# A change to a kernel

A Trainium2 kernel in raw Bass. Each change is traced through the code before it is run; then its result is given, and at the end why.

## The inputs

From the reference program:

~~~python
kernel_name = 'mk_xattn_seq_d2_seqx_r8_8b004c'
~~~

The reference program's inputs, by name, type and shape:

~~~text
x: float32 [4, 256, 160]
ctx_2048: float32 [4, 1601, 256]
fside_Bx4x4_0: float32 [4, 4, 4]
fside_S_0: float32 [256]
L0_xattn_w_q: float32 [160, 160]
L0_xattn_w_k: float32 [256, 160]
L0_xattn_w_v: float32 [256, 160]
L0_xattn_w_k_ip: float32 [256, 160]
L0_xattn_w_v_ip: float32 [256, 160]
L0_xattn_w_out: float32 [160, 160]
L0_xattn_b_out: float32 [160]
L1_xattn_W_q: float32 [160, 160]
L1_xattn_W_k: float32 [256, 160]
L1_xattn_W_v: float32 [256, 160]
L1_xattn_W_k_ip: float32 [256, 160]
L1_xattn_W_v_ip: float32 [256, 160]
L1_xattn_W_out: float32 [160, 160]
L1_xattn_b_out: float32 [160]
~~~

## The kernel

This version passes the check below. Parts that the changes do not touch are left out, as marked.

~~~python
from contextlib import ExitStack
import numpy as np
import concourse.bass as bass
from concourse import mybir
F32 = mybir.dt.float32
BF16 = mybir.dt.bfloat16
F16 = mybir.dt.float16
U32 = mybir.dt.uint32
ALU = mybir.AluOpType
ACT = mybir.ActivationFunctionType
AX = mybir.AxisListType
P = 128
B, S, D, C = 4, 256, 160, 256
H, DH = 20, 8
TOK = 1601
IP = (8, 4)
TXT = (TOK - IP[0], TOK - IP[1])
NT = (TOK + P - 1) // P
NPAD = NT * P
NK = 1600
PAIRS = H // 2
# ... lines 22 to 28 stand in the diff
K_RUNS = ((0, 3), (3, 2), (5, 1))
SCALE = float(DH) ** -0.5
EPS = 1e-12
NEG = -10000.0
SEM_SCALE = 0.5
SHIFT = (0.0, 14 * float(np.log(2.0)) / SCALE)
KSEG = ((0, 0, 128, 0, 0), (1, 0, 32, 0, 16), (1, 32, 96, 1, 0), (2, 0, 64, 1, 12))
def build(nc, x, ctx_in, bbox, spatial, w, consts, out):
    top = ExitStack()
    with top:
        def sbuf(name, shape, dt, stack=top):
# ... lines 40 to 46 stand in the diff
        ps_v = top.enter_context(nc.psum_tensor("ps_v", [P, 512], F32))
# ... lines 48 to 60 stand in the diff
        )
        prepare(nc, K, banks, ctx_in, x, w, consts, KS, VS)
        queries(nc, K, 0, banks, w["wq"][0], QS[0])
        attend(nc, K, 0, KS[0], QS[0], VS[0], ps_x, ps_y, ps_t, ps_v, ps_n)
        close(nc, K, 0, banks, w, consts, bbox, spatial, None)
        queries(nc, K, 1, banks, w["wq"][1], QS[1])
        attend(nc, K, 1, KS[1], QS[1], VS[1], ps_x, ps_y, ps_t, ps_v, ps_n)
# ... lines 68 to 73 stand in the diff
            return st.enter_context(nc.sbuf_tensor(name, shape, dt))
        def sem(name):
            return st.enter_context(nc.semaphore(name))
        LAST = TOK - P * (NT - 1)
        TR, KI, KC = (NT + 1) // 2, 12, 400
        e32 = sbuf("e32", [P, NT, C], F32)
# ... lines 80 to 90 stand in the diff
        filled = [sem(f"filled_{n}") for n in range(8)]
        freed = [sem(f"freed_{n}") for n in range(8)]
# ... lines 93 to 98 stand in the diff
        with nc.Block() as block:
            @block.sync
            def _(sp):
                sp.dma_start(K["ident"][:], consts["ident"]).then_inc(const_in, 16)
                sp.dma_start(K["fold"][:], consts["fold"]).then_inc(const_in, 16)
                sp.wait_ge(init, 1)
                def load(b):
                    src = ctx_in[b] if isinstance(b, int) else ctx_in[bass.ds(b, 1)].rearrange("a t c -> (a t) c")
                    sp.dma_start(e32[:, 0:NT - 1, :], src[0:P * (NT - 1)].rearrange("(t p) c -> p t c", p=P)).then_inc(ctx_loaded, 16)
                    sp.dma_start(e32[0:LAST, NT - 1, :], src[P * (NT - 1):TOK]).then_inc(ctx_loaded, 16)
                def send(b):
                    for m, r0, rows, l, h0 in KSEG:
                        sp.wait_ge(k2_done, KI * b + 4 * (m + 1))
                        sp.wait_ge(init, 1)
                        for part in range(3):
                            dst = KS[l][h0:h0 + rows // DH, bass.ds(b, 1), part]
# ... lines 115 to 123 stand in the diff
                    sp.dma_start(wv[:, :, l * D:(l + 1) * D], w["wv"][l].rearrange("(c p) n -> p c n", p=P)).then_inc(weights_in, 16)
                sp.dma_start(K["xq"][:], x.rearrange("b (h p) c -> p (b h) c", p=P)).then_inc(const_in, 16)
                def turn(b):
                    sp.wait_ge(el_done, 2 * b)
                    sp.wait_ge(freed[TR - 1], fills(b - 1, TR - 1))
# ... lines 129 to 139 left out
            def _(pe):
                pe.wait_ge(const_in, 48)
                pe.wait_ge(weights_in, 64)
                def batch(b, first):
# ... lines 144 to 148 left out
                    for n in range(TR):
                        ps = bank(n)
                        for t in range(2 * n, min(2 * n + 2, NT)):
                            for c in range(2):
                                at = ((t % 2) * 2 + c) * P
# ... lines 154 to 157 left out
                    for n in range(KI):
                        m, kc = n // 4, n % 4
                        rows = min(P, 2 * D - m * P)
                        ps = bank(TR + n)
# ... lines 162 to 166 left out
                    for t in range(NT):
                        n = TR + KI + t
                        ps = bank(n)
# ... lines 170 to 176 left out
            def copy_transposed(eng, copy, b, n):
                nt = 2 if n < TR - 1 else 1
                eng.wait_ge(filled[n], fills(b, n))
# ... lines 180 to 185 stand in the diff
                    for n in (1, 3, 5):
                        copy_transposed(act, nc.scalar.copy, b, n)
                    if not first:
                        act.wait_ge(k_sent, 16 * 3 * len(KSEG) * b)
                    for n in range(KI):
                        m, kc = n // 4, n % 4
                        rows = min(P, 2 * D - m * P)
# ... lines 193 to 236 stand in the diff
                nc.gpsimd.memset(K["kb"][KROWS:KROWS + 2, :, 0:TXT[0]], 1.0).then_inc(pool_init, 1)
                pool.wait_ge(pool_init, 6)
                for b in range(1, B):
                    batch(b)
            @block.vector
            def _(dve):
# ... lines 243 to 248 stand in the diff
                dve.wait_ge(init, 4)
                def batch(b, first):
                    for n in (0, 2, 4, 6):
                        copy_transposed(dve, nc.vector.tensor_copy, b, n)
                    dve.wait_ge(freed[6], fills(b, 6))
                    ipd = K["ipT"][:, :, b, :] if isinstance(b, int) else K["ipT"][:, :, bass.ds(b, 1), :].rearrange("p c b n -> p c (b n)")
                    nc.vector.tensor_copy(ipd, ctxT[:, :, TOK - IP[0]:TOK]).then_inc(ip_done, 1)
                    if not first:
                        dve.wait_ge(filled[7], fills(b, 31) - 4)
                    nc.vector.tensor_copy(wv[:, :, 2 * D:2 * D + IP[1]], ctxT[:, :, TOK - IP[1]:TOK]).then_inc(ip_done, 1)
                    nc.vector.tensor_reduce(amax[:, 0:1], e32[:], AX.XY, ALU.max, apply_absolute_value=True).then_inc(amax_done, 1)
                    for n in range(KI):
                        m, kc = n // 4, n % 4
                        rows = min(P, 2 * D - m * P)
# ... lines 263 to 265 left out
                        r = rem[0:rows, n % 2, :]
                        dve.wait_ge(k0_done, KI * b + n + 1)
                        nc.vector.tensor_tensor(r, banks[(TR + n) % 8][0:rows, 0:KC], k0, ALU.subtract).then_inc(freed[(TR + n) % 8], 1)
                        dve.wait_ge(freed[(TR + n) % 8], fills(b, TR + n))
                        nc.vector.tensor_copy(k1, r).then_inc(k1_done, 1)
# ... lines 271 to 297 stand in the diff
def queries(nc, K, layer, banks, wq, QS):
    with ExitStack() as st:
        def sbuf(name, shape, dt):
            return st.enter_context(nc.sbuf_tensor(f"{name}_{layer}", shape, dt))
        def sem(name):
            return st.enter_context(nc.semaphore(f"{name}_{layer}"))
# ... lines 304 to 308 left out
        w_in, turned, xT_done, made, q_done = sem("w_in"), sem("turned"), sem("xT_done"), sem("made"), sem("q_done")
        cut = (sem("cut_0"), sem("cut_1"))
        sent = sem("sent")
        with nc.Block() as block:
            @block.sync
            def _(sp):
# ... lines 315 to 318 left out
                for m in range(2):
                    h0, nh = ((0, P // DH), (P // DH, R1 // DH))[m]
                    for j, part in enumerate(Q_PART):
                        dst = QS[h0:h0 + nh, j].rearrange("h d b q -> h d (b q)")
# ... lines 323 to 325 left out
            def _(pe):
# ... lines 327 to 332 left out
                for n in range(2):
                    for m, (c0, c1) in enumerate(((0, P), (P, D))):
                        ps = banks[4 + 2 * m + n][0:c1 - c0, :]
# ... lines 336 to 365 left out
def attend(nc, K, layer, KS, QS, VS, ps_x, ps_y, ps_t, ps_v, ps_n):
    with ExitStack() as st:
        def sbuf(name, shape, dt):
            return st.enter_context(nc.sbuf_tensor(f"{name}_{layer}", shape, dt))
        def sem(name):
            return st.enter_context(nc.semaphore(f"{name}_{layer}"))
# ... lines 372 to 384 stand in the diff
        shift = sbuf("shift", [P, 4], F32)
        mp = sbuf("mp", [P, 2, 4, 2], BF16)
        ready = sem("ready")
        kq_loaded = [sem(f"kq_loaded_{n}") for n in range(RING)]
        v_loaded = [sem(f"v_loaded_{n}") for n in range(2)]
        chunk_made, chunk_max = sem("chunk_made"), sem("chunk_max")
# ... lines 391 to 404 stand in the diff
        def uses(k, o, n):
            return (4 // n) * k + o // n + 1
        def steps(eng, step):
# ... lines 408 to 414 left out
        def has(k, o, d):
            return not isinstance(k, int) or 0 <= o + d < G
        with nc.Block() as block:
            @block.sync
            def _(sp):
                sp.wait_ge(ready, 2)
                def load(k, o):
                    s, n = 4 * k + o, o % RING
                    if not isinstance(s, int) or s >= RING:
                        sp.wait_ge(st_made, NT * (s - RING + 1))
                        sp.wait_ge(ready, 2)
                    for i in range(2):
                        for j, parts in K_RUNS:
                            src = KS[bass.ds(2 * (k + o // B) + i, 1), o % B, 0:parts, :, 0:NV].rearrange("h j d k -> (h j d) k")
                            r0 = 48 * i + DH * j
                            sp.dma_start(kb[r0:r0 + DH * parts, n, 0:NV], src).then_inc(kq_loaded[n], 16)
                        src = QS[bass.ds(2 * (k + o // B) + i, 1), :, :, o % B, :].rearrange("h j d q -> (h j d) q")
                        sp.dma_start(qb[48 * i:48 * i + 48, n, i * S:(i + 1) * S], src).then_inc(kq_loaded[n], 16)
# ... lines 433 to 442 stand in the diff
                        load_v(0, s - 1)
                with sp.Fori(1, G // 4, 1) as k:
                    for o in range(4):
# ... lines 446 to 449 left out
            def _(pe):
                pe.wait_ge(ready, 2)
                def scores(k, o, c):
# ... lines 453 to 455 left out
                    hh, e = c // 2, c % 2
# ... lines 457 to 459 left out
                    ps = (ps_x, ps_y)[c % 2]
# ... lines 461 to 466 left out
                def turn_max(k, o):
                    if not has(k, o, 1):
                        return
                    s = 4 * k + o
                    pe.wait_ge(m_parts, s + 2)
# ... lines 472 to 488 stand in the diff
                    if not has(k, o, 0):
                        return
# ... lines 491 to 504 stand in the diff
                        at_least(pe, acc_out, s - 1)
                        pe.wait_ge(v_loaded[n], 16 * uses(k, o - 1, 2))
                    pe.wait_ge(exp_done, NT * (s - 1) + tiles[-1] + 1)
# ... lines 508 to 538 stand in the diff
                        if t == 2:
                            turn_result(k, o)
                        if t in CHUNK_AT[layer]:
                            d, c = CHUNK_AT[layer][t]
                            scores(k, o + d - 1, c)
                        if t % 2 == 1:
# ... lines 545 to 582 stand in the diff
                            nc.scalar.activation(pe32[:, o % 2, t, :], ps_t[:, TURN(o, TILE_POS(t)), :], ACT.Exp, scale=SCALE).then_inc(exp_done, 1)
                            if layer and (t % 2 == 1 or t == NT - 1):
# ... lines 585 to 594 stand in the diff
            def _(pool):
                nc.gpsimd.memset(shift[:], SHIFT[layer]).then_inc(ready, 1)
                pool.wait_ge(ready, 2)
                def step(k, o):
                    if not has(k, o, 1):
# ... lines 600 to 602 left out
                    nc.gpsimd.tensor_tensor(mn[:, n], mm[:, n], shift[:], ALU.add).then_inc(m2, 1)
# ... lines 604 to 611 left out
            def _(dve):
# ... lines 613 to 615 left out
                def step(k, o):
                    s = 4 * k + o
                    def chunk(d, c):
# ... lines 619 to 625 left out
                        src = (ps_x, ps_y)[c % 2][:].rearrange("p a b -> p (a b)")[:, 0:w]
                        nc.vector.tensor_reduce(mx[:, (o + d) % 2, c:c + 1], src, AX.X, ALU.max).then_inc(chunk_max, 1)
                        if c == 7:
# ... lines 629 to 631 left out
                            nc.vector.tensor_reduce(mm[:, (o + d) % 2], mx[:, (o + d) % 2].rearrange("p (h e) -> p h e", e=2),
                                                    AX.X, ALU.max, negate=True).then_inc(m1, 1)
                    def low(n):
                        if not layer or not has(k, o, 0):
                            return
                        t0, t1 = 2 * n, min(2 * n + 2, NT)
# ... lines 638 to 643 stand in the diff
                        if t % 2 == 0 and t:
                            low(t // 2 - 1)
                    low(HALVES - 1)
                steps(dve, step)
def close(nc, K, layer, banks, w, consts, bbox, spatial, out):
    with ExitStack() as st:
        def sbuf(name, shape, dt):
            return st.enter_context(nc.sbuf_tensor(f"{name}_{layer}", shape, dt))
        def sem(name):
            return st.enter_context(nc.semaphore(f"{name}_{layer}"))
        n = IP[layer]
        W = H * n
        CH = ((0, P), (P, D))
# ... lines 657 to 671 left out
        rz = sbuf("rz", [P, G, NH, 2], F32)
# ... lines 673 to 681 left out
        centred, exp_done, prob_done = sem("centred"), sem("exp_done"), sem("prob_done")
# ... lines 683 to 701 left out
        with nc.Block() as block:
# ... lines 703 to 806 left out
            def _(dve):
                done = [0]
                def link(ins):
                    done[0] += 1
                    ins.then_inc(dve_step, 1)
                    dve.wait_ge(dve_step, done[0])
                vec = nc.vector
# ... lines 814 to 817 left out
                if layer:
                    vec.tensor_tensor(sq[:], K["ipT"][:, :, :, tok], K["ipT"][:, :, :, tok], ALU.mult).then_inc(sq_done, 1)
                dve.wait_ge(loaded, 16 * NLOAD)
                dve.wait_ge(kip_out, 2)
                for i in range(2):
                    rows = CH[i][1] - CH[i][0]
                    vec.tensor_tensor(bk[i][:], kip[i][:].unsqueeze(2).to_broadcast([rows, B, H, n]),
                                      mask_k[i][:].rearrange("p (h n) -> p h n", n=n).unsqueeze(1).to_broadcast([rows, B, H, n]),
                                      ALU.mult).then_inc(bk_done, 1)
                for b in range(B):
                    dve.wait_ge(bv_made, b + 1)
# ... lines 829 to 845 stand in the diff
                    link(vec.reciprocal(norm[:], norm[:]))
# ... lines 847 to 853 stand in the diff
                    for b in range(B):
                        e = extra[:, NH * b:NH * (b + 1)].rearrange("p u h n -> p (u h) n")
                        last = vec.tensor_tensor(e, e, ipn[:, b].unsqueeze(1).to_broadcast([P, NH * H, n]), ALU.mult)
                    link(last)
# ... lines 858 to 867 left out
                for u in range(U):
                    dve.wait_ge(sc_made, u + 1)
                    add = extra[:, u] if layer else extra[:, u].to_broadcast([P, H, n])
                    last = vec.scalar_tensor_tensor(out=sc[:, u].rearrange("p (h n) -> p h n", n=n),
                                                    in0=banks[u][:, 0:W].rearrange("p (h n) -> p h n", n=n), scalar=SCALE,
                                                    in1=add, op0=ALU.mult, op1=ALU.add)
                link(last)
                flat = sc[:].rearrange("p u (h n) -> p (u h) n", n=n)
# ... lines 876 to 886 stand in the diff
                link(vec.tensor_reduce(ssum[:], flat, AX.X, ALU.add))
                link(vec.reciprocal(ssum[:], ssum[:]))
                if layer:
                    s4 = ssum[:].rearrange("p (b h k) -> p b h k", b=B, h=NH)
                    link(vec.tensor_tensor(s4, s4, spat[:].unsqueeze(1).unsqueeze(3).to_broadcast([P, B, NH, H]), ALU.mult))
                vec.tensor_tensor(flat, flat, ssum[:].unsqueeze(2).to_broadcast([P, U * H, n]), ALU.mult).then_inc(prob_done, 1)
                for u in range(U):
                    dve.wait_ge(o_made, u + 1)
                    vec.tensor_tensor(both[:, u, :], banks[u][:, 0:D], text[:, u, :], ALU.add).then_inc(o_out, 1)
                dve.wait_ge(base_done, 1)
                for u in range(U):
                    dve.wait_ge(y_made, u + 1)
                    vec.tensor_tensor(K["xq"][:, u, :], banks[u][:, 0:D], base[:, u, :], ALU.add).then_inc(y_out, 1)
def kernel(**inputs):
# ... lines 901 to 905 left out
    def give(name, a):
        a = np.ascontiguousarray(a)
        arrays[f"in_{name}"] = a
# ... lines 909 to 919 stand in the diff
    grid = np.stack([gx[0:P], gy[0:P], gy[P:S]], axis=1)
    give("c_ident", np.eye(P, dtype=f))
    give("c_ones", np.ones((P, P), f))
    give("c_fold", fold)
# ... lines 924 to 931 left out
    w = dict(
        wq=a(("L0_xattn_w_q", "L1_xattn_W_q")), wk=a(("L0_xattn_w_k", "L1_xattn_W_k")),
        wv=a(("L0_xattn_w_v", "L1_xattn_W_v")), wk_ip=a(("L0_xattn_w_k_ip", "L1_xattn_W_k_ip")),
# ... lines 935 to 940 left out
~~~

## The check

Each version is built for the chip and then run in the instruction-level simulator with its race detector on. The run must end, and the outputs must be finite and agree with the reference within bounds. A version can fail by a data race, a semaphore race, a deadlock, NaN or inf, wrong values, a read of memory that it has not written, or a refusal by the build. The simulator fills memory that was never written with NaN and refuses most reads of bytes that still belong to an earlier tile.

## Change 1, to the kernel above

~~~diff
--- before.py
+++ after.py
@@ -22,7 +22,9 @@
 G = B * PAIRS
 NH = S // P
 U = B * NH
-VW = 13
+VW = (9, 13)
+AT = 14
+XW = AT + C + AT
 RING = 4
 KROWS = 96
 Q_PART = (0, 0, 0, 1, 1, 2)
@@ -40,7 +42,8 @@
             return stack.enter_context(nc.sbuf_tensor(name, shape, dt))
         KS = [nc.dram_tensor(f"k_parts_{l}", [H, B, 3, DH, NK], BF16).ap() for l in range(2)]
         QS = [nc.dram_tensor(f"q_parts_{l}", [H, 6, DH, B, S], BF16).ap() for l in range(2)]
-        VS = [nc.dram_tensor(f"v_cols_{l}", [PAIRS, B, P, NT * 2 * VW], F32).ap() for l in range(2)]
+        VS = [nc.dram_tensor("v_cols_0", [PAIRS, B, P, NT * 2 * VW[0]], F32).ap(),
+              nc.dram_tensor("v_cols_1", [PAIRS, B, P, 2 * NT * 2 * VW[1]], F16).ap()]
         ps_x = top.enter_context(nc.psum_tensor("ps_x", [P, 2, 512], F32))
         ps_y = top.enter_context(nc.psum_tensor("ps_y", [P, 2, 512], F32))
         ps_t = top.enter_context(nc.psum_tensor("ps_t", [P, 2, 512], F32))
@@ -48,13 +51,13 @@
         ps_n = top.enter_context(nc.psum_tensor("ps_n", [P, 512], F32))
         banks = [ps_x[:, 0], ps_x[:, 1], ps_y[:, 0], ps_y[:, 1], ps_t[:, 0], ps_t[:, 1], ps_v[:, :], ps_n[:, :]]
         K = dict(
-            ident=sbuf("ident", [P, P], F32), identb=sbuf("identb", [P, P], BF16), fold=sbuf("fold", [P, 2 * VW], F32),
+            ident=sbuf("ident", [P, P], F32), identb=sbuf("identb", [P, P], BF16), fold=sbuf("fold", [P, 2 * VW[0]], F32),
             xq=sbuf("xq", [P, U, D], F32),
             qT0=sbuf("qT0", [P, U * P], F32), qT1=sbuf("qT1", [D - P, U * P], F32),
             ipT=sbuf("ipT", [P, 2, B, IP[0]], F32),
-            eh=sbuf("eh", [P, B, NT, C], F16), el=sbuf("el", [P, B, NT, C], F16),
-            einv=sbuf("einv", [P, B], F32),
-            res=sbuf("res", [P, G, NH, 2 * VW], F32),
+            eh=sbuf("eh", [P, B, NT, XW], F16), el=sbuf("el", [P, B, NT, XW], F16),
+            inv=sbuf("inv", [P, 3, B], F32),
+            res=sbuf("res", [P, G * NH * 2 * VW[1]], F32),
             n2=sbuf("n2", [P, G, 4], F32),
             kb=sbuf("kb", [P, RING, NPAD], BF16),
             qb=sbuf("qb", [P, RING, 2 * S], BF16),
@@ -68,6 +71,8 @@
         close(nc, K, 1, banks, w, consts, bbox, spatial, out)
 CHUNK_AT = ({0: (1, 2), 2: (1, 3), 4: (1, 4), 5: (1, 5), 6: (1, 6), 8: (1, 7), 10: (2, 0), 12: (2, 1)},
             {0: (1, 1), 2: (1, 2), 3: (1, 3), 5: (1, 4), 6: (1, 5), 8: (1, 6), 9: (1, 7), 11: (2, 0)})
+def result_of(K, layer):
+    return K["res"][:, 0:G * NH * 2 * VW[layer]].rearrange("p (g h i v) -> p g h i v", g=G, h=NH, i=2)
 def prepare(nc, K, banks, ctx_in, x, w, consts, KS, VS):
     with ExitStack() as st:
         def sbuf(name, shape, dt):
@@ -80,11 +85,15 @@
         ctxT = sbuf("ctxT", [P, 2, NPAD], F32)
         kp = sbuf("kp", [P, 3, 3, NK], BF16)
         rem = sbuf("rem", [P, 2, KC], F32)
-        vaug = sbuf("vaug", [P, 2 * PAIRS, NT, 2, VW], F32)
+        vaug = sbuf("vaug", [P, PAIRS, NT, 2, VW[0]], F32)
+        vcut = sbuf("vcut", [P, PAIRS, 2, NT, 2, VW[1]], F16)
         wk = sbuf("wk", [P, 2, 2 * D], F32)
         wv = sbuf("wv", [P, 2, 2 * D + IP[1]], F32)
-        amax = sbuf("amax", [P, 2], F32)
-        ebits = sbuf("ebits", [P, 4], U32)
+        amax = sbuf("amax", [P, 4], F32)
+        expo = sbuf("expo", [P, 3], U32)
+        total = sbuf("total", [P, 3], U32)
+        field = sbuf("field", [P, 2, 3], U32)
+        scales = sbuf("scales", [P, 3], U32)
         const_in, weights_in, init = sem("const_in"), sem("weights_in"), sem("init")
         pool_init = sem("pool_init")
         ctx_loaded = sem("ctx_loaded")
@@ -93,6 +102,7 @@
         ip_done, k0_done, k1_done, k2_done = sem("ip_done"), sem("k0_done"), sem("k1_done"), sem("k2_done")
         v_sent, k_sent = sem("v_sent"), sem("k_sent")
         amax_done, amax_all, bits = sem("amax_done"), sem("amax_all"), sem("bits")
+        vh_done = sem("vh_done")
         eh_done, el_done = sem("eh_done"), sem("el_done")
         def fills(b, n):
             return 4 * b + n // 8 + 1
@@ -115,9 +125,8 @@
                             sp.dma_start(dst, kp[r0:r0 + rows, m, part, :]).then_inc(k_sent, 16)
                     sp.wait_ge(freed[7], fills(b, 31))
                     sp.wait_ge(init, 1)
-                    for l in range(2):
-                        dst = VS[l][:, bass.ds(b, 1)].rearrange("g b p n -> p b g n")
-                        sp.dma_start(dst, vaug[:, l * PAIRS:(l + 1) * PAIRS].rearrange("p g t i n -> p g (t i n)")).then_inc(v_sent, 16)
+                    for l, v in ((0, vaug[:].rearrange("p g t i n -> p g (t i n)")), (1, vcut[:].rearrange("p g c t i n -> p g (c t i n)"))):
+                        sp.dma_start(VS[l][:, bass.ds(b, 1)].rearrange("g b p n -> p b g n"), v).then_inc(v_sent, 16)
                 load(0)
                 for l in range(2):
                     sp.dma_start(wk[:, :, l * D:(l + 1) * D], w["wk"][l].rearrange("(c p) n -> p c n", p=P)).then_inc(weights_in, 16)
@@ -180,6 +189,15 @@
                 src = banks[n][:, 0:nt * 2 * P].rearrange("p (t c q) -> p c t q", t=nt, c=2)
                 dst = ctxT[:, :, 2 * n * P:(2 * n + nt) * P].rearrange("p c (t q) -> p c t q", t=nt)
                 copy(dst, src).then_inc(freed[n], 1)
+            def context_part(part, rows, b, t0, t1):
+                if isinstance(b, int):
+                    return part[0:rows, b, t0:t1, AT:AT + C]
+                return part[0:rows, bass.ds(b, 1), t0:t1, AT:AT + C].rearrange("p b t c -> p (b t) c")
+            def v_pieces(n, t, rows):
+                dots = banks[n % 8][0:rows, 2 * D:2 * D + IP[1]].unsqueeze(1).unsqueeze(1).to_broadcast([rows, PAIRS, 2, IP[1]])
+                return ((1, [vcut[0:rows, :, c, t, :, 0:DH] for c in range(2)],
+                         banks[n % 8][0:rows, D:2 * D].rearrange("p (g i d) -> p g i d", g=PAIRS, i=2)),
+                        (2, [vcut[0:rows, :, c, t, :, DH + 1:VW[1]] for c in range(2)], dots))
             @block.scalar
             def _(act):
                 def batch(b, first):
@@ -193,44 +211,44 @@
                         act.wait_ge(filled[(TR + n) % 8], fills(b, TR + n))
                         nc.scalar.copy(kp[0:rows, m, 0, kc * KC:(kc + 1) * KC], banks[(TR + n) % 8][0:rows, 0:KC]).then_inc(k0_done, 1)
                         if n == 3:
-                            act.wait_ge(bits, 4 * (b + 1))
-                            scale = ebits[:, 2:3].bitcast(F32)
+                            act.wait_ge(bits, 6 * (b + 1))
+                            scale = scales[:, 0:1].bitcast(F32)
                             act.wait_ge(init, 3)
                             for t0, t1, rows in ((0, NT - 1, P), (NT - 1, NT, TXT[1] - P * (NT - 1))):
-                                dst = K["eh"][0:rows, b, t0:t1, :] if isinstance(b, int) else K["eh"][0:rows, bass.ds(b, 1), t0:t1, :].rearrange("p b t c -> p (b t) c")
-                                nc.scalar.activation(dst, e32[0:rows, t0:t1, :], ACT.Copy, scale=scale[0:rows]).then_inc(eh_done, 1)
+                                nc.scalar.activation(context_part(K["eh"], rows, b, t0, t1), e32[0:rows, t0:t1, :], ACT.Copy,
+                                                     scale=scale[0:rows]).then_inc(eh_done, 1)
                     act.wait_ge(pool_init, 4)
                     if not first:
                         act.wait_ge(v_sent, 16 * 2 * b)
                     for t in range(NT):
                         n = TR + KI + t
                         act.wait_ge(filled[n % 8], fills(b, n))
-                        for l in range(2):
-                            rows = min(P, TXT[l] - t * P)
-                            nc.scalar.copy(vaug[0:rows, l * PAIRS:(l + 1) * PAIRS, t, :, 0:DH],
-                                           banks[n % 8][0:rows, l * D:(l + 1) * D].rearrange("p (g i d) -> p g i d", g=PAIRS, i=2))
+                        rows = min(P, TXT[0] - t * P)
+                        nc.scalar.copy(vaug[0:rows, :, t, :, 0:DH], banks[n % 8][0:rows, 0:D].rearrange("p (g i d) -> p g i d", g=PAIRS, i=2))
                         rows = min(P, TXT[1] - t * P)
-                        dots = banks[n % 8][0:rows, 2 * D:2 * D + IP[1]].unsqueeze(1).unsqueeze(1)
-                        nc.scalar.copy(vaug[0:rows, PAIRS:2 * PAIRS, t, :, DH + 1:VW],
-                                       dots.to_broadcast([rows, PAIRS, 2, IP[1]])).then_inc(freed[n % 8], 1)
+                        for which, dst, src in v_pieces(n, t, rows):
+                            last = nc.scalar.activation(dst[0], src, ACT.Copy, scale=scales[0:rows, which:which + 1].bitcast(F32))
+                        last.then_inc(vh_done, 1)
                 batch(0, True)
                 with act.Fori(1, B, 1) as b:
                     batch(b, False)
             @block.gpsimd
             def _(pool):
-                nc.gpsimd.memset(vaug[:], 0.0).then_inc(pool_init, 1)
+                nc.gpsimd.memset(vaug[:], 0.0)
+                nc.gpsimd.memset(vcut[:], 0.0).then_inc(pool_init, 1)
                 pool.wait_ge(pool_init, 1)
-                for l in range(2):
+                for l, ones in ((0, vaug[:, :, :, :, DH]), (1, vcut[:, :, 0, :, :, DH])):
                     rows = TXT[l] - P * (NT - 1)
-                    ones = vaug[:, l * PAIRS:(l + 1) * PAIRS, :, :, DH]
                     nc.gpsimd.memset(ones[:, :, 0:NT - 1], 1.0)
                     last = nc.gpsimd.memset(ones[0:rows, :, NT - 1], 1.0)
                 last.then_inc(pool_init, 3)
+                pool.wait_ge(amax_done, 1)
+                nc.gpsimd.partition_all_reduce(amax[:, 3:4], amax[:, 2:3], P, bass.bass_isa.ReduceOp.max).then_inc(amax_all, 1)
                 def batch(b):
-                    pool.wait_ge(amax_done, b + 1)
+                    pool.wait_ge(amax_done, b + 2)
                     nc.gpsimd.partition_all_reduce(amax[:, 1:2], amax[:, 0:1], P, bass.bass_isa.ReduceOp.max).then_inc(amax_all, 1)
                 batch(0)
-                pool.wait_ge(amax_all, 1)
+                pool.wait_ge(amax_all, 2)
                 nc.gpsimd.memset(K["qb"][:], 0.0)
                 nc.gpsimd.memset(K["kb"][:, :, TXT[0]:NPAD], 0.0).then_inc(pool_init, 1)
                 pool.wait_ge(pool_init, 5)
@@ -243,6 +261,9 @@
                 nc.vector.memset(e32[64:P, NT - 1, :], 0.0).then_inc(init, 1)
                 nc.vector.memset(K["eh"][:, :, NT - 1, :], 0.0).then_inc(init, 1)
                 nc.vector.memset(K["el"][:, :, NT - 1, :], 0.0).then_inc(init, 1)
+                nc.vector.memset(expo[:, 0:1], 118)
+                dve.wait_ge(weights_in, 64)
+                nc.vector.tensor_reduce(amax[:, 2:3], wv[:, :, D:2 * D], AX.XY, ALU.max, apply_absolute_value=True).then_inc(amax_done, 1)
                 dve.wait_ge(init, 3)
                 dve.wait_ge(const_in, 48)
                 nc.vector.tensor_copy(K["identb"][:], K["ident"][:]).then_inc(init, 1)
@@ -271,27 +292,41 @@
                         dve.wait_ge(k1_done, KI * b + n + 1)
                         nc.vector.tensor_tensor(k2, r, k1, ALU.subtract).then_inc(k2_done, 1)
                         if n == 1:
-                            dve.wait_ge(amax_all, b + 1)
+                            dve.wait_ge(amax_all, b + 2)
                             if not first:
                                 dve.wait_ge(el_done, 2 * b)
-                            e = ebits[:, 0:1]
-                            nc.vector.tensor_scalar(e, amax[:, 1:2].bitcast(U32), 23, None, ALU.logical_shift_right).then_inc(bits, 1)
-                            dve.wait_ge(bits, 4 * b + 1)
-                            nc.vector.tensor_scalar(e, e, 15, None, ALU.max).then_inc(bits, 1)
-                            dve.wait_ge(bits, 4 * b + 2)
-                            nc.vector.tensor_scalar(ebits[:, 1:2], e, -1, 268, ALU.mult, ALU.add)
-                            nc.vector.tensor_scalar(ebits[:, 3:4], e, -14, None, ALU.add).then_inc(bits, 1)
-                            dve.wait_ge(bits, 4 * b + 3)
-                            einv = K["einv"][:, b:b + 1] if isinstance(b, int) else K["einv"][:, bass.ds(b, 1)]
-                            nc.vector.tensor_scalar(einv.bitcast(U32), ebits[:, 3:4], 23, None, ALU.logical_shift_left)
-                            nc.vector.tensor_scalar(ebits[:, 2:3], ebits[:, 1:2], 23, None, ALU.logical_shift_left).then_inc(bits, 1)
-                            dve.wait_ge(bits, 4 * b + 4)
+                                dve.wait_ge(freed[7], fills(b - 1, 31))
+                            if first:
+                                nc.vector.tensor_scalar(expo[:, 1:2], amax[:, 3:4].bitcast(U32), 23, None, ALU.logical_shift_right)
+                            nc.vector.tensor_scalar(expo[:, 2:3], amax[:, 1:2].bitcast(U32), 23, None, ALU.logical_shift_right).then_inc(bits, 1)
+                            dve.wait_ge(bits, 6 * b + 1)
+                            nc.vector.tensor_scalar(expo[:, 1:3], expo[:, 1:3], 15, None, ALU.max).then_inc(bits, 1)
+                            dve.wait_ge(bits, 6 * b + 2)
+                            nc.vector.tensor_tensor(total[:], expo[:], expo[:, 2:3].to_broadcast([P, 3]), ALU.add).then_inc(bits, 1)
+                            dve.wait_ge(bits, 6 * b + 3)
+                            nc.vector.tensor_scalar(total[:], total[:], 133, 385, ALU.max, ALU.min).then_inc(bits, 1)
+                            dve.wait_ge(bits, 6 * b + 4)
+                            nc.vector.tensor_scalar(field[:, 0], total[:], -1, 386, ALU.mult, ALU.add)
+                            nc.vector.tensor_scalar(field[:, 1], total[:], -132, None, ALU.add).then_inc(bits, 1)
+                            dve.wait_ge(bits, 6 * b + 5)
+                            inv = K["inv"][:, :, b:b + 1] if isinstance(b, int) else K["inv"][:, :, bass.ds(b, 1)]
+                            nc.vector.tensor_scalar(inv.bitcast(U32), field[:, 1].unsqueeze(2), 23, None, ALU.logical_shift_left)
+                            nc.vector.tensor_scalar(scales[:], field[:, 0], 23, None, ALU.logical_shift_left).then_inc(bits, 1)
+                            dve.wait_ge(bits, 6 * b + 6)
                         if n in (5, 6):
                             t0, t1, rows = ((0, NT - 1, P), (NT - 1, NT, TXT[1] - P * (NT - 1)))[n - 5]
-                            at = (lambda a: a[0:rows, b, t0:t1, :]) if isinstance(b, int) else (lambda a: a[0:rows, bass.ds(b, 1), t0:t1, :].rearrange("p b t c -> p (b t) c"))
                             dve.wait_ge(eh_done, 2 * b + n - 4)
-                            nc.vector.scalar_tensor_tensor(out=at(K["el"]), in0=e32[0:rows, t0:t1, :], scalar=ebits[0:rows, 2:3].bitcast(F32),
-                                                           in1=at(K["eh"]), op0=ALU.mult, op1=ALU.subtract).then_inc(el_done, 1)
+                            nc.vector.scalar_tensor_tensor(out=context_part(K["el"], rows, b, t0, t1), in0=e32[0:rows, t0:t1, :],
+                                                           scalar=scales[0:rows, 0:1].bitcast(F32),
+                                                           in1=context_part(K["eh"], rows, b, t0, t1), op0=ALU.mult, op1=ALU.subtract).then_inc(el_done, 1)
+                    for t in range(NT):
+                        n = TR + KI + t
+                        rows = min(P, TXT[1] - t * P)
+                        dve.wait_ge(vh_done, NT * b + t + 1)
+                        for which, dst, src in v_pieces(n, t, rows):
+                            last = nc.vector.scalar_tensor_tensor(out=dst[1], in0=src, scalar=scales[0:rows, which:which + 1].bitcast(F32),
+                                                                  in1=dst[0], op0=ALU.mult, op1=ALU.subtract)
+                        last.then_inc(freed[n % 8], 1)
                 batch(0, True)
                 with dve.Fori(1, B, 1) as b:
                     batch(b, False)
@@ -372,13 +407,15 @@
         NV = TXT[layer]
         CUT = ((NV + 1) // 2, NV // 2)
         kb, qb = K["kb"], K["qb"]
-        vb = sbuf("vb", [P, 2, NT, 2, VW], F32)
+        cols = VW[layer]
+        vb = sbuf("vb", [P, 2, 1 + layer, NT, 2, cols], F16 if layer else F32)
         pe32 = sbuf("pe32", [P, 2, NT, 2 * S], F32)
         if layer:
             ph = sbuf("ph", [P, 2, NT, 2 * S], F16)
             pl = sbuf("pl", [P, 2, NT, 2 * S], F16)
             junk = sbuf("junk", [P, 2, S], F32)
-        acc = sbuf("acc", [P, 2, S], F32)
+        else:
+            acc = sbuf("acc", [P, 2, S], F32)
         mx = sbuf("mx", [P, 2, 8], F32)
         mm = sbuf("mm", [P, 2, 4], F32)
         mn = sbuf("mn", [P, 2, 4], F32)
@@ -391,14 +428,17 @@
         m1, m2, m3, m_parts = sem("m1"), sem("m2"), sem("m3"), sem("m_parts")
         m_turned, m_rows = sem("m_turned"), sem("m_rows")
         st_made, exp_done = sem("st_made"), sem("exp_done")
-        acc_made, acc_out, turned, turned_out = sem("acc_made"), sem("acc_out"), sem("turned"), sem("turned_out")
         if layer:
             half_done, low_done, norm_made, norm_out = sem("half_done"), sem("low_done"), sem("norm_made"), sem("norm_out")
+            v_placed = sem("v_placed")
+        else:
+            acc_made, acc_out, turned, turned_out = sem("acc_made"), sem("acc_out"), sem("turned"), sem("turned_out")
         HALVES = (NT + 1) // 2
+        USES = NT + (1 if layer else 2)
         def TILE_POS(t):
-            return t if t < 3 else t + 1 if t < NT - 1 else NT + 1
+            return USES - 1 if t == NT - 1 else t + 1 if t > 2 and not layer else t
         def TURN(o, pos):
-            return (o + pos) % 2
+            return (o * USES + pos) % 2
         def at_least(eng, semaphore, value):
             if not isinstance(value, int) or value > 0:
                 eng.wait_ge(semaphore, value)
@@ -433,10 +473,10 @@
                 def load_v(k, o):
                     s = 4 * k + o
                     if not isinstance(s, int) or s >= 2:
-                        sp.wait_ge(acc_made, s - 1)
+                        sp.wait_ge(v_placed if layer else acc_made, s - 1)
                         sp.wait_ge(ready, 2)
                     src = VS[bass.ds(k + o // B, 1), o % B].rearrange("g p n -> (g p) n")
-                    sp.dma_start(vb[:, o % 2].rearrange("p t i n -> p (t i n)"), src).then_inc(v_loaded[o % 2], 16)
+                    sp.dma_start(vb[:, o % 2].rearrange("p c t i n -> p (c t i n)"), src).then_inc(v_loaded[o % 2], 16)
                 for s in range(RING):
                     load(0, s)
                     if s:
@@ -472,17 +512,17 @@
                     if has(k, o, 0):
                         pe.wait_ge(exp_done, NT * s + NT - 2)
                     for hh in range(4):
-                        last = pe.matmul(ps_t[KROWS:KROWS + 2, TURN(o, NT), hh * P:(hh + 1) * P], mp[:, (o + 1) % 2, hh, :], K["identb"][:],
+                        last = pe.matmul(ps_t[KROWS:KROWS + 2, TURN(o, USES - 2), hh * P:(hh + 1) * P], mp[:, (o + 1) % 2, hh, :], K["identb"][:],
                                          start=True, stop=True)
                     last.then_inc(m_turned, 1)
                 def turn_result(k, o):
-                    if not has(k, o, -2):
+                    if layer or not has(k, o, -2):
                         return
                     s = 4 * k + o
                     pe.wait_ge(acc_out, s - 1)
                     at_least(pe, exp_done, NT * s + 2 if has(k, o, 0) else NT * G)
                     for h in range(NH):
-                        last = pe.matmul(ps_t[:, TURN(o, 3), 32 * h:32 * h + 2 * VW], acc[:, o % 2, h * P:(h + 1) * P], K["fold"][:],
+                        last = pe.matmul(ps_t[:, TURN(o, 3), 32 * h:32 * h + 2 * cols], acc[:, o % 2, h * P:(h + 1) * P], K["fold"][:],
                                          start=True, stop=True)
                     last.then_inc(turned, 1)
                 def exponents(k, o, t):
@@ -491,14 +531,14 @@
                     s, n = 4 * k + o, o % RING
                     if t == 0:
                         pe.wait_ge(m_rows, s + 1)
-                    if t == 4 and has(k, o, -2):
+                    if t == 4 and not layer and has(k, o, -2):
                         pe.wait_ge(turned_out, s - 1)
                     elif t:
-                        at_least(pe, exp_done, NT * s + t - (0 if t in (3, NT - 1) else 1))
+                        at_least(pe, exp_done, NT * s + t - (0 if t == NT - 1 or t == 3 and not layer else 1))
                     pe.matmul(ps_t[:, TURN(o, TILE_POS(t)), :], kb[0:KROWS + 2, n, t * P:(t + 1) * P], qb[0:KROWS + 2, n, :],
                               start=True, stop=True).then_inc(st_made, 1)
                 def products(k, o, tiles):
-                    if not has(k, o, -1):
+                    if layer or not has(k, o, -1):
                         return
                     s, n = 4 * k + o, (o - 1) % 2
                     if tiles[0] == 0:
@@ -508,31 +548,30 @@
                     for i in range(2):
                         for t in tiles:
                             r0 = 32 * (2 * i + t % 2)
-                            last = pe.matmul(ps_v[r0:r0 + VW, 0:S], vb[:, n, t, i, :], pe32[:, n, t, i * S:(i + 1) * S],
+                            last = pe.matmul(ps_v[r0:r0 + cols, 0:S], vb[:, n, 0, t, i, :], pe32[:, n, t, i * S:(i + 1) * S],
                                              start=(t < 2), stop=(t >= NT - 2))
                     if tiles[-1] == NT - 1:
                         last.then_inc(acc_made, 1)
-                def norm_unit(k, o, q):
+                def unit(k, o, q):
                     s, n = 4 * k + o, (o - 1) % 2
                     hh, t = q // NT, q % NT
                     if t == 0:
-                        at_least(pe, norm_out, 4 * (s - 1) + hh)
+                        at_least(pe, norm_out, 4 * (s - 1) + hh - 1)
                     if hh == 0:
+                        if t == 0:
+                            pe.wait_ge(v_placed, s)
                         pe.wait_ge(low_done, HALVES * (s - 1) + t // 2 + 1)
-                    b = (o - 1) % B
+                    b, c0 = (o - 1) % B, (1, AT)[hh // NH]
                     hi, lo = ph[:, n, t, hh * P:(hh + 1) * P], pl[:, n, t, hh * P:(hh + 1) * P]
-                    eh, el = K["eh"][:, b, t, :], K["el"][:, b, t, :]
-                    pe.matmul(ps_n[:, 0:C], hi, eh, start=(t == 0), stop=False)
-                    pe.matmul(ps_n[:, 0:C], hi, el, start=False, stop=False)
-                    last = pe.matmul(ps_n[:, 0:C], lo, eh, start=False, stop=(t == NT - 1))
+                    eh, el = K["eh"][:, b, t, c0:c0 + cols + C], K["el"][:, b, t, c0:c0 + cols + C]
+                    ps = (ps_v, ps_n)[hh % 2][:, 0:cols + C]
+                    pe.matmul(ps, hi, eh, start=(t == 0), stop=False)
+                    pe.matmul(ps, hi, el, start=False, stop=False)
+                    last = pe.matmul(ps, lo, eh, start=False, stop=(t == NT - 1))
                     if t == NT - 1:
                         last.then_inc(norm_made, 1)
                 def step(k, o):
                     for t in range(NT):
-                        units = range(4 * t, 4 * t + 4) if layer and has(k, o, -1) else ()
-                        before = [q for q in units if q // NT != (4 * t + 3) // NT]
-                        for q in before:
-                            norm_unit(k, o, q)
                         if t == NT - 1:
                             turn_max(k, o)
                         exponents(k, o, t)
@@ -545,38 +584,45 @@
                             products(k, o, (t - 1, t))
                         elif t == NT - 1:
                             products(k, o, (t,))
-                        for q in units:
-                            if q not in before:
-                                norm_unit(k, o, q)
+                        if layer and has(k, o, -1):
+                            for q in range(4 * t, 4 * t + 4):
+                                unit(k, o, q)
                 steps(pe, step)
             @block.scalar
             def _(act):
                 def step(k, o):
                     s = 4 * k + o
-                    def square(d, hh):
+                    def unit_out(d, hh):
                         if not layer or not has(k, o, d):
                             return
                         act.wait_ge(norm_made, 4 * (s + d) + hh + 1)
                         g = 4 * (s + d) + hh
+                        i, h = hh // NH, hh % NH
+                        ps = (ps_v, ps_n)[hh % 2]
+                        v0, c0 = ((0, cols), (C, 0))[i]
                         dst = K["n2"][:].rearrange("p g h -> p (g h)")
                         dst = dst[:, g:g + 1] if isinstance(g, int) else dst[:, bass.ds(g, 1)]
                         if not isinstance(g, int) or g >= 2:
                             act.wait_ge(norm_out, g - 1)
-                        nc.scalar.activation(junk[:, hh % 2, :], ps_n[:, 0:C], ACT.Square, accum_out=dst).then_inc(norm_out, 1)
-                    square(-2, 3)
-                    if has(k, o, -2):
+                        nc.scalar.activation(junk[:, hh % 2, :], ps[:, c0:c0 + C], ACT.Square, accum_out=dst)
+                        dst = result_of(K, 1)[:, s + d, h, i, :] if isinstance(s, int) else \
+                            result_of(K, 1)[:, bass.ds(s + d, 1), h, i, :].rearrange("p g v -> p (g v)")
+                        nc.scalar.copy(dst, ps[:, v0:v0 + cols]).then_inc(norm_out, 1)
+                    unit_out(-2, 3)
+                    if has(k, o, -2) and not layer:
                         act.wait_ge(acc_made, s - 1)
                         nc.scalar.copy(acc[:, o % 2, :], ps_v[:, 0:S]).then_inc(acc_out, 1)
                     for t in range(NT):
-                        if t in (3, 6, 9):
-                            square(-1, t // 3 - 1)
+                        if t in (4, 7, 10):
+                            unit_out(-1, t // 3 - 1)
                         if t == NT - 1 and has(k, o, 1):
                             act.wait_ge(m_turned, s + 2)
-                            nc.scalar.copy(qb[KROWS:KROWS + 2, (o + 1) % RING, :], ps_t[KROWS:KROWS + 2, TURN(o, NT), :]).then_inc(m_rows, 1)
+                            nc.scalar.copy(qb[KROWS:KROWS + 2, (o + 1) % RING, :], ps_t[KROWS:KROWS + 2, TURN(o, USES - 2), :]).then_inc(m_rows, 1)
                         if has(k, o, 0):
                             if t == 0 and (not isinstance(s, int) or s >= 2):
-                                act.wait_ge(acc_made, s - 1)
-                                if layer:
+                                if not layer:
+                                    act.wait_ge(acc_made, s - 1)
+                                else:
                                     act.wait_ge(low_done, HALVES * (s - 1))
                                     act.wait_ge(norm_made, 4 * (s - 1))
                             act.wait_ge(st_made, NT * s + t + 1)
@@ -585,10 +631,11 @@
                                 t0 = t - t % 2
                                 act.wait_ge(exp_done, NT * s + t + 1)
                                 nc.scalar.copy(ph[:, o % 2, t0:t + 1, :], pe32[:, o % 2, t0:t + 1, :]).then_inc(half_done, 1)
-                        if t == 2 and has(k, o, -2):
+                        if t == 2 and not layer and has(k, o, -2):
                             act.wait_ge(turned, s - 1)
-                            dst = K["res"][:, s - 2] if isinstance(s, int) else K["res"][:, bass.ds(s - 2, 1)].rearrange("p g h n -> p (g h) n")
-                            src = ps_t[:, TURN(o, 3), 0:32 * NH].rearrange("p (h n) -> p h n", h=NH)[:, :, 0:2 * VW]
+                            dst = result_of(K, 0).rearrange("p g h i v -> p g h (i v)")
+                            dst = dst[:, s - 2] if isinstance(s, int) else dst[:, bass.ds(s - 2, 1)].rearrange("p g h n -> p (g h) n")
+                            src = ps_t[:, TURN(o, 3), 0:32 * NH].rearrange("p (h n) -> p h n", h=NH)[:, :, 0:2 * cols]
                             nc.scalar.copy(dst, src).then_inc(turned_out, 1)
                 steps(act, step)
             @block.gpsimd
@@ -638,6 +685,13 @@
                         dve.wait_ge(half_done, HALVES * s + n + 1)
                         nc.vector.tensor_tensor(pl[:, o % 2, t0:t1, :], pe32[:, o % 2, t0:t1, :], ph[:, o % 2, t0:t1, :],
                                                 ALU.subtract).then_inc(low_done, 1)
+                    if layer and has(k, o, 0):
+                        dve.wait_ge(v_loaded[o % 2], 16 * uses(k, o, 2))
+                        at_least(dve, norm_made, 4 * (s - 3))
+                        for c, part in enumerate((K["eh"], K["el"])):
+                            for i, c0 in enumerate((1, AT + C)):
+                                last = nc.vector.tensor_copy(part[:, o % B, :, c0:c0 + cols], vb[:, o % 2, c, :, i, :])
+                        last.then_inc(v_placed, 1)
                     for t in range(NT):
                         if t in CHUNK_AT[layer]:
                             chunk(*CHUNK_AT[layer][t])
@@ -829,17 +883,19 @@
                     for i, (r0, r1) in enumerate(RC):
                         last = vec.tensor_tensor(bv[i][:, b, :], banks[2 + b][0:r1 - r0, i * D:(i + 1) * D], mask_v[i][:], ALU.mult)
                     last.then_inc(bv_done, 1)
-                res = K["res"]
-                sums = res[:].rearrange("p g h (i v) -> p (g h) i v", i=2)[:, :, :, DH]
+                res = result_of(K, layer)
+                sums = res.rearrange("p g h i v -> p (g h) i v")[:, :, :, DH]
                 if layer:
                     dve.wait_ge(root_done, 2)
                     link(vec.tensor_scalar(ipn[:], ipn[:], EPS, None, ALU.max))
                     link(vec.reciprocal(ipn[:], ipn[:]))
-                    link(vec.tensor_scalar(ipn[:], ipn[:], SEM_SCALE, None, ALU.mult))
+                    for b in range(B):
+                        last = vec.tensor_scalar(ipn[:, b], ipn[:, b], K["inv"][:, 2, b:b + 1], SEM_SCALE, ALU.mult, ALU.mult)
+                    link(last)
                     for b in range(B):
                         for h in range(NH):
                             g = slice(b, G, B)
-                            last = vec.tensor_scalar(norm[:, g, h, :], root[:, g, h:4:NH], K["einv"][:, b:b + 1], None, ALU.mult)
+                            last = vec.tensor_scalar(norm[:, g, h, :], root[:, g, h:4:NH], K["inv"][:, 0, b:b + 1], None, ALU.mult)
                     link(last)
                     link(vec.scalar_tensor_tensor(out=norm[:].rearrange("p g h i -> p (g h) i"), in0=sums, scalar=EPS,
                                                   in1=norm[:].rearrange("p g h i -> p (g h) i"), op0=ALU.mult, op1=ALU.max))
@@ -847,7 +903,7 @@
                     for u in range(U):
                         b, h = u // NH, u % NH
                         g = slice(b, G, B)
-                        dots = res[:, g, h, :].rearrange("p g (i v) -> p g i v", i=2)[:, :, :, DH + 1:VW]
+                        dots = res[:, g, h, :, DH + 1:VW[1]]
                         last = vec.tensor_tensor(extra[:, u].rearrange("p (g i) n -> p g i n", i=2), dots,
                                                  norm[:, g, h, :].unsqueeze(3).to_broadcast([P, PAIRS, 2, n]), ALU.mult)
                     link(last)
@@ -876,11 +932,15 @@
                 link(vec.tensor_reduce(smax[:], flat, AX.X, ALU.max))
                 vec.tensor_tensor(flat, flat, smax[:].unsqueeze(2).to_broadcast([P, U * H, n]), ALU.subtract).then_inc(centred, 1)
                 link(vec.reciprocal(rz[:].rearrange("p g h i -> p (g h) i"), sums))
+                if layer:
+                    for b in range(B):
+                        last = vec.tensor_scalar(rz[:, b:G:B], rz[:, b:G:B], K["inv"][:, 1, b:b + 1], None, ALU.mult)
+                    link(last)
                 for u in range(U):
                     b, h = u // NH, u % NH
                     g = slice(b, G, B)
                     last = vec.tensor_tensor(text[:, u].rearrange("p (g i d) -> p g i d", i=2, d=DH),
-                                             res[:, g, h, :].rearrange("p g (i v) -> p g i v", i=2)[:, :, :, 0:DH],
+                                             res[:, g, h, :, 0:DH],
                                              rz[:, g, h, :].unsqueeze(3).to_broadcast([P, PAIRS, 2, DH]), ALU.mult)
                 link(last)
                 dve.wait_ge(exp_done, 1)
@@ -909,11 +969,11 @@
         aps[name] = nc.dram_tensor(f"in_{name}", a.shape, mybir.dt.from_np(a.dtype), kind="ExternalInput").ap()
     for name, a in inputs.items():
         give(name, a)
-    fold = np.zeros((P, 2 * VW), f)
+    fold = np.zeros((P, 2 * VW[0]), f)
     for i in range(2):
         for odd in range(2):
-            for v in range(VW):
-                fold[32 * (2 * i + odd) + v, i * VW + v] = 1
+            for v in range(VW[0]):
+                fold[32 * (2 * i + odd) + v, i * VW[0] + v] = 1
     side = 16
     at = np.arange(S)
     gx, gy = (at % side).astype(f) / f(side - 1), (at // side).astype(f) / f(side - 1)
~~~

### Trace

1. Hunks in order.
   - Constants: `VW = (9, 13)`, `AT = 14`, `XW = 284`.
   - DRAM: `v_cols_1` is F16 with hi/lo parts. K: `fold`, `eh`/`el` widened, `inv`, flat `res`.
   - `prepare`: `vaug`, `vcut`, `amax[4]`, `expo`/`total`/`field`/`scales`, `vh_done`. ACT makes V hi and DVE makes V lo, then increments `freed`. Pool zeroes and fills ones, with one more all-reduce.
   - `attend`: `vb` parts, no `acc` in layer 1, `v_placed`, `USES`/`TURN`. `unit` uses `ps_v` and `ps_n`, `unit_out` is new, and DVE places V beside the context.
   - `close`: `inv` scalings and `result_of`. Host: `fold`.

2. Does SBUF hold layer 1 of `attend`? Bytes per partition:
   - `eh`+`el`: 2·4·13·284·2 = 59072. `res`: 40·2·26·4 = 8320. `kb` 13312, `qb` 4096, `xq` 5120, `qT0`+`qT1` 8192.
   - `ident`+`identb` 768, `ipT` 256, `n2` 640, `fold` 72, `inv` 48. K is 99896.
   - Local: `pe32` 53248, `ph`+`pl` 53248, `junk` 2048, `vb` 2·2·13·2·13·2 = 2704, small tiles about 176.
   - Total is about 211320, against about 208 KiB. About 1.5 KB remains, with padding of small tiles inside that. It fits narrowly.
   - `prepare`: `vaug` 9360 + `vcut` 13520 replace 27040, so its own part shrinks.

3. Are the exponents right? `total` = (118+E, W+E, 2E). `field[:,0]` = 386−total gives scale 2^(259−total), and `field[:,1]` = total−132 gives 2^(total−259), the exact inverse. The clamp 133..385 keeps both fields in 1..253. Context: |e| < 2^(E−126), scaled below 2^15. V: at most 256·2^(W+E−252); dots: at most 256·2^(2E−252); both scaled below 2^15. fp16 holds them. Values stay far below 2^24, so fp32 arithmetic on U32 is exact, and the shift is a bit operation.

4. Semaphores of the scale chain. `amax_done` is 1 after the weight reduce, then b+2 per batch; `amax_all` likewise. DVE waits `amax_all, b + 2`, and Pool waits `amax_done, b + 2`. The weight reduce waits `weights_in, 64`, four DMAs that sync issues after only `init` 1, already given by DVE's first memset. There is no cycle. `bits` rises six per batch: 1, 2, 3, 4, 5, 6, and ACT waits `6 * (b + 1)`. `expo[:, 0:1]` is written by DVE before the reduce that increments `amax_done`, whose completion comes back through `amax_all`.

5. Can `scales` be overwritten while V of the previous batch reads it? DVE waits `freed[7], fills(b - 1, 31)` = 4b. The last V fill is n = 7+12+12 = 31, bank 7, freed by DVE after `vh_done`, so both engines' reads are behind it.

6. V banks: ACT writes `vaug` and `vcut` hi and increments `vh_done` on its last instruction. DVE waits NT·b+t+1, reads the same bank, writes lo and increments `freed`. ACT is then on another bank, and PE refills only after `freed`. For t = 0 of batch 1 DVE waits 14, following 13 from batch 0. Sync sends after `freed[7]` = 4b+4, which covers ACT's writes through `vh_done`. Reuse of `vcut` is guarded by ACT's `v_sent, 32*b`, and DVE follows ACT. The STT has one PSUM input and three free dims, [10, 2, 8] or [10, 2, 4].

7. Zeros and ones: Pool zeroes both arrays, then `pool_init` 1, ones, +3, and ACT waits 4. Ones go into part 0 only, so lo's column 8 stays 0. Rows 61..127 of tile 12 stay zero in `vcut`. The `eh`/`el` memset of tile 12 covers all 284 columns. Pool's plain in-order memsets touch the same partitions core by core.

8. Does any unit read unwritten columns? DVE places V at 1..13 and 270..282. A unit reads 1..269 for i=0 and 14..282 for i=1. Columns 0 and 283 are never read. `v0, c0` = (0,13) or (256,0) match. 269 fp32 columns fit a bank. Odd start columns are multiples of 2 bytes, which is the alignment the Trainium skill's SBUF page asks for.

9. Placement hazards. Step s writes batch slot s%4, last read by the units of s−4. Those finish at `norm_made` = 4(s−4)+4 = 4(s−3), the value waited for. At s=4 that is 4, while s<4 needs none. PE waits `v_placed, s` before reading s−1's placement. `vb` reuse waits `v_placed` ≥ s−1, meaning s−2 placed. For s=39: 38. The closing lines match.

10. Units in `ps_v`/`ps_n`. Group g uses bank g%2, and reuse needs g−2 read, count g−1 = 4(s−1)+hh−1, as written. Groups end at q = 12, 25, 38, 51, PE tiles 3, 6, 9, 12. ACT reads them at t = 4, 7, 10 and at the next step's start. PE hh=2 begins at t=6 and needs ACT's t=4 read; exponents(6) already needs `exp_done` through tile 4, behind it. hh=3 at t=9 needs ACT's t=7, whose input ended at t=6. No cycle. `norm_out` is on the second ACT read, so both reads are covered.

11. `ps_t` parity. Layer 0: USES 15 gives the old positions. Layer 1: tiles 0..11 at 0..11, max turn at 12, tile 12 at 13. Tile t waits NT·s+t−1, which is tile t−2 read. Tile 12 waits NT·s+12, tile 11 read. Tile 0 follows position 12, covered by `m_rows, s + 1`. Tile 1 waits NT·s, covering old tile 12. The max turn waits NT·s+11, tile 10 read. 14 positions is even, so all steps agree.

12. Removed waits: layer 1's `acc_made` guarded `pe32` for `products`, which now returns at once. The remaining readers are DVE's subtract and ACT's half copy; `low_done` covers them, and `norm_made` 4(s−1) covers `ph`/`pl`. The sequence helper's lines are left out; layer 0 still needs the two tail steps.

13. `close`: norms take `inv` 0, `ipn` takes `inv` 2, `rz` takes `inv` 1; the ones column is unscaled, so `sums` is too. `n2` order (i, h) fits `h:4:NH`. Layer 0's fold of 18 columns fits `32*h` slots. In `ps_v`, rows 9..12 of each band hold finite values met by fold zeros.

14. Weighing: no fault follows. The riskiest new access is DVE writing V columns into `eh`/`el` while PE streams other batch slots, closed by `at_least(dve, norm_made, 4 * (s - 3))` and `pe.wait_ge(v_placed, s)`. What remains is the narrow SBUF margin and builder rules not printed. The forecast is a pass.

Verdict before the run: it passes the check (chance of passing: 80 in 100).

### Result

The version was refused by the build.

~~~text
AssertionError: scalar_tensor_tensor: in1 lowers to [[6760, 128], [676, 10], [13, 2], [1, 8]], which has 3 free dimensions of more than one element; the compiler back end takes at most two besides the partition dimension (contiguous dimensions merge: slice or rearrange the operand so that they do, or issue one scalar_tensor_tensor per outer index) (the compiler back end: "ScalarTensorTensor instruction requires 2D or 3D inputs")
  line 65, in build: prepare(nc, K, banks, ctx_in, x, w, consts, KS, VS)
  line 259, in prepare: @block.vector
  line 330, in _: batch(0, True)
  line 327, in batch: last = nc.vector.scalar_tensor_tensor(out=dst[1], in0=src, scalar=scales[0:rows, which:which + 1].bitcast(F32),
~~~

## Trying a fix

The message rejects `in1` of the new V subtraction. `in1=dst[0]` with `which` 1 is `vcut[0:rows, :, 0, t, :, 0:DH]`. A `vcut` row has 10·2·13·2·13 = 6760 elements, so the pair index steps 676, the head index `i` steps 13, and eight columns step 1. Since 2·13 is not 676 and 8 is not 13, nothing merges: three free dimensions against a limit of two. Step 6 counted these three and let them stand. `out=dst[1]` has the same layout, and the `which` 2 operands differ only in their four columns. A repair can issue one subtraction per `i`, for both pieces, and free the bank after the last. Reordering `vcut` would instead move the DRAM layout and every reader. The `el` subtraction has only tile and column dimensions, so it stays.

~~~diff
--- before.py
+++ after.py
@@ -325,6 +325,8 @@
                         dve.wait_ge(vh_done, NT * b + t + 1)
                         for which, dst, src in v_pieces(n, t, rows):
-                            last = nc.vector.scalar_tensor_tensor(out=dst[1], in0=src, scalar=scales[0:rows, which:which + 1].bitcast(F32),
-                                                                  in1=dst[0], op0=ALU.mult, op1=ALU.subtract)
+                            for i in range(2):
+                                last = nc.vector.scalar_tensor_tensor(out=dst[1][:, :, i, :], in0=src[:, :, i, :],
+                                                                      scalar=scales[0:rows, which:which + 1].bitcast(F32),
+                                                                      in1=dst[0][:, :, i, :], op0=ALU.mult, op1=ALU.subtract)
                         last.then_inc(freed[n % 8], 1)
                 batch(0, True)
~~~

Each subtraction now has ten pairs and eight or four columns, two free dimensions on every operand; the broadcast dots keep a zero pair step. The four instructions cover the same elements, and `freed` still rises once, on the last, so the counts stand. No space is added. What remains is what the refusal hid: the narrow SBUF total in `attend`, the placement of V beside the context and the new scaling, none of which has run. A pass is likelier than not. Chance of passing: 77 in 100.

The patched version stopped with an error in the simulator.

~~~text
ValueError: sem-ge-reg wait on semaphore #212 (norm_made_1) compares with register DVE_tmp_7108 = -4, which the hardware reads as unsigned 4294967292. A wait value must be between 0 and 2147483647.
~~~

### A second try, on top of the first

The first fault is gone: the version builds, and another fault that the refusal hid now shows, in layer 1 of `attend`. DVE's only wait on `norm_made` is `at_least(dve, norm_made, 4 * (s - 3))`, which change 1 added. The value -4 means s = 2. `at_least` drops a value that is not positive only when it is a Python integer; inside the runtime loop it goes to a register. The loop, whose head is left out, therefore likely enters at s = 2. A repair can use a value that is never negative there, yet still covers the units of s-4. `4 * (s - 2)` is 0 at s = 2 and asks for the units of s-3, which come later. The other new register waits on printed lines are nonnegative from s = 2.

~~~diff
--- before.py
+++ after.py
@@ -690,5 +690,5 @@
                     if layer and has(k, o, 0):
                         dve.wait_ge(v_loaded[o % 2], 16 * uses(k, o, 2))
-                        at_least(dve, norm_made, 4 * (s - 3))
+                        at_least(dve, norm_made, 4 * (s - 2))
                         for c, part in enumerate((K["eh"], K["el"])):
                             for i, c0 in enumerate((1, AT + C)):
~~~

The register starts at 0, and every later wait is stronger than the slot reuse needs. No cycle follows: before step s, DVE's `low` needed the last exponentials of s-1, and PE issues their `exponents` after all units of s-3. The units of s-3 need only placements and maxima from earlier DVE steps. Layer 1 and its `close` have still not run to the end, so a race or wrong values there could remain; a pass is likelier. Chance of passing: 82 in 100.

The patched version passed the check.

The pass confirms both patches in the simulator; the patched version was not run on a chip. The second patch cures the fault. Its wait for the units of s-3 exceeds what slot reuse needs, but `low` already implies that order, so the stronger count adds no ordering. The loop's entry at s = 2 was inferred from the -4; the loop's head is left out. "differ only in their four columns" is false: the `which` 2 source is a broadcast. "need only placements and maxima from earlier DVE steps" is false too: the units of s-3 also wait for `low_done` from DVE's `low` of step s-3, which is earlier as well, so there is still no cycle.

## Why change 1 failed

The rule comes from the refusal: `scalar_tensor_tensor` takes at most two free dimensions of more than one element besides the partition, counted after contiguous ones merge. Slicing eight or four columns out of a 13-wide row of `vcut` leaves a gap between heads, and the part and tile dimensions lie between pair and head, so no two of its dimensions merge. The PSUM source of the first piece is a contiguous run of 160 and is not the problem. Before the change ACT alone copied V out of PSUM, and this subtraction did not exist.

The second rule comes from the simulator: a wait value held in a register is read as unsigned, so it must not go below zero. As read, the negative count could never be reached, although the early steps need no wait at all. `at_least` skips only Python integers. The count written has to be nonnegative at the smallest s that the loop's register reaches. The version before the change had no placement of V beside the context, so nothing needed this wait.

On a chip. The build refuses this version, so no program exists and nothing reaches a chip.

The trace in hindsight. Step 6 went wrong. It wrote that the STT "has one PSUM input and three free dims, [10, 2, 8] or [10, 2, 4]", which is the refused shape, and closed without asking how many free dimensions this instruction takes. That ACT's `activation` takes such a pattern on the same pieces does not show that `scalar_tensor_tensor` does.

The printed code gave a hint, though not the rule: its other `scalar_tensor_tensor` calls keep to two free dimensions. `context_part` gives tiles by channels, and of the two in `close` one flattens to "p (g h) i" and the other works on "p h n". Step 14's "no fault follows" is false; it left "builder rules not printed" as a remaining risk, although this operand was already on the page.

Step 9 has a second gap. "At s=4 that is 4, while s<4 needs none" settles which steps need the wait, but not what is emitted for the others. The printed test `not isinstance(value, int) or value > 0` shows that a register value is waited on whatever its sign. The loop's start is left out, so the exact value could not be read from the page, but the question of its lower bound could be asked. Step 14 carries the same gap when it calls the placement "closed by" this wait. The patched version passes with `4 * (s - 2)`.

To carry over. When a change adds a `scalar_tensor_tensor`, lower out, in0 and in1 to step/count pairs, merge two neighbours only where the outer step is the inner step times the inner count, and check that at most two free dimensions of more than one element remain. When it adds a wait whose count is a register expression, also evaluate it where it is smallest over the loop, here the first step: a guard on Python integers does not keep it from going negative.
